# A change to a kernel

A Trainium2 kernel in raw Bass. Each change is traced through the code before it is run; then its result is given, and at the end why.

## The inputs

From the reference program:

~~~python
kernel_name = 'mk_decoder_postln_d1_seqx_r4_000eb5'
~~~

The reference program's inputs, by name, type and shape:

~~~text
x: float32 [1, 2048, 256]
ctx_1024: float32 [1, 1601, 256]
L0_attn_Wq: float32 [256, 512]
L0_attn_Wk: float32 [256, 512]
L0_attn_Wv: float32 [256, 512]
L0_attn_Wo: float32 [512, 256]
L0_attn_bo: float32 [256]
L0_xattn_Wq: float32 [256, 256]
L0_xattn_bq: float32 [256]
L0_xattn_Wk: float32 [256, 256]
L0_xattn_bk: float32 [256]
L0_xattn_Wv: float32 [256, 256]
L0_xattn_bv: float32 [256]
L0_xattn_Wo: float32 [256, 256]
L0_xattn_bo: float32 [256]
L0_ffn_gate_w: float32 [16, 256]
L0_ffn_w1: float32 [16, 128, 256]
L0_ffn_w3: float32 [16, 128, 256]
L0_ffn_w2: float32 [16, 256, 128]
L0_ffn_sw1: float32 [128, 256]
L0_ffn_sw3: float32 [128, 256]
L0_ffn_sw2: float32 [256, 128]
~~~

## The kernel

This version passes the check below. Parts that the changes do not touch are left out, as marked.

~~~python
from contextlib import ExitStack
import concourse.bass as bass
from concourse import mybir
F32 = mybir.dt.float32
BF16 = mybir.dt.bfloat16
F32R = mybir.dt.float32r
I32 = mybir.dt.int32
U32 = mybir.dt.uint32
ALU = mybir.AluOpType
ACT = mybir.ActivationFunctionType
X = mybir.AxisListType.X
XY = mybir.AxisListType.XY
P = 128
SEQ, DIM = 2048, 256
KEYS = 1601
TILES = SEQ // P
CHUNK = 512
CHUNKS = SEQ // CHUNK
TPC = CHUNK // P
DK = DIM // P
S_HEADS, S_DH = 8, 64
S_HID = S_HEADS * S_DH
SF = S_HID // P
S_SCALE = S_DH ** -0.5
C_HEADS, C_DH = 16, 16
C_SCALE = C_DH ** -0.5
GROUP = 4
GROUPS = C_HEADS // GROUP
KT = -(-KEYS // P)
LASTK = KEYS - (KT - 1) * P
VW = P // GROUP
SPLIT = 3
LEVELS = 2
SROWS = SPLIT * C_DH
# ... lines 35 to 37 left out
SIDES = 2
HALF = P // SIDES
PAIRS = GROUP // SIDES
MAIN = KEYS // CHUNK
REST = -(-(KEYS - MAIN * CHUNK) // 2) * 2
PIECES = MAIN + 1
# ... lines 44 to 51 stand in the diff
MOVE_DEN_AT = 7
DEN = CHUNK * GROUP // P
EXPERTS, HID, TOPK = 16, 128, 4
FFN = EXPERTS + 1
W_PARTS = DK + 1
GATE_FIRST = (CHUNKS - 1) * TPC
EPS = 1e-5
BATCHES = 2
TOKEN_TILES = (GATE_FIRST, TILES - GATE_FIRST)
FIRST_TOKEN = (0, GATE_FIRST)
# ... lines 62 to 66 left out
STAGE_BATCH = (0, 0, 0, 1)
# ... lines 68 to 70 left out
STAGE_HALF = tuple(n // 2 for n in STAGE_TILES)
# ... lines 72 to 88 left out
def krows(kt):
    return P if kt < KT - 1 else LASTK
# ... lines 91 to 95 left out
def decoder_layer(nc, a, out):
    with ExitStack() as ctx:
        def sb(name, shape, dt=F32):
            return ctx.enter_context(nc.sbuf_tensor(name, shape, dt))
        def sem(name):
            return ctx.enter_context(nc.semaphore(name))
# ... lines 102 to 111 left out
        def bank(n, w=1):
            return psum[:, n * CHUNK:(n + w) * CHUNK]
        NUM_BANK = 3
        x_rows = sb("x_rows", [P, TILES, ROW])
        x_sb = x_rows[:, :, 0:DIM]
# ... lines 117 to 119 left out
        ident = sb("ident", [P, P])
        half_neg = sb("half_neg", [P, TPC])
        stats = sb("stats", [P, TPC, 6])
        meanvar = sb("meanvar", [P, TPC, 2])
        var_eps = sb("var_eps", [P, TPC])
        rstd = sb("rstd", [P, TPC])
        bq_c = sb("bq_c", [P, DK])
# ... lines 127 to 133 left out
        bo_row, bv_row, boc_row = rows[:, 0, :], rows[:, 1, :], rows[:, 2, :]
# ... lines 135 to 145 left out
        before = sb("before", [P, P], F32R)
# ... lines 147 to 152 left out
        KW, VALS = C_HEADS // SIDES * KEYS, KT * C_HEADS * VW
        region1 = as_written.enter_context(nc.sbuf_tensor("region1", [P, KW + VALS], F32))
        ekT = region1[:, 0:SF * SEQ].rearrange("p (f n) -> p f n", f=SF)
        xk = region1[:, SF * SEQ:SF * SEQ + DK * S_HID].rearrange("p (k n) -> p k n", k=DK)
        vals = region1[:, KW:KW + VALS].rearrange("p (g t h w) -> p g t h w", g=GROUPS, t=KT, h=GROUP)
        region2 = as_written.enter_context(nc.sbuf_tensor("region2", [P, (3 * GROUP + 4 * PAIRS) * CHUNK], F32))
        def r2(at, n):
            return region2[:, at:at + n]
        ek = r2(0, TILES * CHUNK).rearrange("p (t n) -> p t n", t=TILES)
# ... lines 162 to 171 stand in the diff
        as_written.close()
        for_experts = ExitStack()
        w_all = for_experts.enter_context(
            nc.sbuf_tensor("w_all", [P, (EXPERTS + W_GAP) * W_PARTS, DIM], F32))
        sums = for_experts.enter_context(nc.sbuf_tensor("sums", [P, TILES, DIM], F32))
        given = for_experts.enter_context(nc.sbuf_tensor("given", [P, G_SLOTS, TOPK, DIM], F32))
        for_experts.close()
        kstack = sb("kstack", [P, C_HEADS // SIDES, KEYS], F32R)
        sb("place_of_vals_and_prob", [P, VALS + 3 * GROUP * CHUNK])
        qstack = sb("qstack", [P, 4, PAIRS, CHUNK], F32R)
        in_attention = ExitStack()
        xT = in_attention.enter_context(nc.sbuf_tensor("xT", [P, DK, SEQ], F32))
        region3 = in_attention.enter_context(nc.sbuf_tensor("region3", [P, R3], F32))
        def r3(at, n):
            return region3[:, at:at + n]
        wq_s, wk_s, wv_s = (r3(1024 * n, 1024).rearrange("p (k n) -> p k n", k=DK) for n in range(3))
        wo_s = r3(3072, 1024).rearrange("p (f n) -> p f n", f=SF)
        fold = r3(4096, 1024).rearrange("p (f n) -> p f n", f=SF)
# ... lines 190 to 195 stand in the diff
        den_c = sb("den_c", [P, DK, CHUNK])
        x2T = sb("x2T", [P, DK, CHUNK])
        w_shared = sb("w_shared", [P, W_PARTS, DIM])
        x_in = sb("x_in", [P, X_SLOTS, ROW])
        xT_in = sb("xT_in", [P, 3, DIM])
# ... lines 201 to 204 left out
        y_out = sb("y_out", [P, Y_SLOTS, DIM])
# ... lines 206 to 220 left out
        kc_ready, kc_copied, k_split, k_written, k_stacked, vc_ready, vc_copied, vals_ready, ones_written = sems(
            "kc_ready", "kc_copied", "k_split", "k_written", "k_stacked", "vc_ready", "vc_copied", "vals_ready",
            "ones_written")
        zeros_written, k_cleared, q_cleared = sems("zeros_written", "k_cleared", "q_cleared")
        (q_ready, q_centred, q_exp, qn_ready, qT_ready, qT_copied, y_ready, y_read, b_var, b_rstd,
         x1_ready, x1T_ready, x1T_copied, qp_ready, qf_copied, q_split, q_written) = sems(
# ... lines 227 to 229 left out
        q_stacked = sems(*(f"q_stacked{g}" for g in range(GROUPS)))
# ... lines 231 to 238 left out
        cleared_rows, sorted_cleared, x1_biased = sems("cleared_rows", "sorted_cleared", "x1_biased")
# ... lines 240 to 258 left out
        CHUNK_STEPS = GROUPS * KT
# ... lines 260 to 263 left out
        for c in range(CHUNKS - 1):
            first = CHUNK_STEPS * (c + 1)
# ... lines 266 to 277 left out
        for step in range(STEPS):
            STEP_SLOT.append(STEP_SLOT[-1] + GROUP + (step in EXTRA))
        def slot(s, j):
            return STEP_SLOT[s] + j
        LAST_GROUP = KT * (CHUNKS * GROUPS - 1)
        WIDE_FROM = STEP_SLOT[LAST_GROUP]
        WIDE_RING = tuple((WIDE_FROM + k) % 3 for k in range(3)) + (4, 5, 6, 7)
        assert units_until(LAST_GROUP - 3) == CHUNKS * GROUPS * UNITS
# ... lines 286 to 288 left out
            return bank(WIDE_RING[(n - WIDE_FROM) % len(WIDE_RING)])
        def emptied(s, j):
            return slot(s, j) + 1
        def extra_slot(what, arg):
# ... lines 293 to 299 stand in the diff
        for i in range(-AHEAD, len(WORK) + BEHIND):
            if i in LAST:
                IN_TURN.append(LAST[i])
            if i + AHEAD < len(WORK):
# ... lines 304 to 311 left out
        SCATTER_AT = {37 + 2 * k: divmod(k, TPC) for k in range(TOPK * TPC)}
        SORT_AT = {}
        for stage, first, pace in ((0, 114, 2), (1, 166, 1.5), (2, 196, 0.75)):
# ... lines 315 to 334 left out
        def _(sp):
            for n in range(CHUNKS):
                sp.dma_start(xT[:, :, n * CHUNK:(n + 1) * CHUNK],
                             a["xT"][:, n * CHUNK:(n + 1) * CHUNK].rearrange("(k p) n -> p k n", p=P)).then_inc(ld_xT[n], 16)
            sp.dma_start(ctxT, a["ctxT"].rearrange("(k p) n -> p k n", p=P)).then_inc(ld_ctx, 16)
            sp.dma_start(wk_c, a["L0_xattn_Wk"].rearrange("(k p) n -> p k n", p=P)).then_inc(ld_ctx, 16)
            sp.dma_start(x_sb[:, :, :], a["x"].rearrange("(t p) n -> p t n", p=P)).then_inc(ld_x, 16)
# ... lines 342 to 345 left out
            for row, name in ((bo_row, "L0_attn_bo"), (bv_row, "L0_xattn_bv"), (boc_row, "L0_xattn_bo")):
                sp.dma_start(row[:, :], a[name].rearrange("(a n) -> a n", a=1).broadcast_to([P, DIM])).then_inc(ld_bias, 16)
            sp.dma_start(bq_c[:, :], a["bq2"]).then_inc(ld_bias, 16)
# ... lines 349 to 357 left out
            for side in range(SIDES):
                sp.dma_start(kstack[HALF * side + SROWS:HALF * side + MROW, :, :].bitcast(F32).rearrange("r h n -> r (h n)"),
                             zeros_d.rearrange("(o a) b -> o (a b)", o=1)[:, 0:KW].broadcast_to([MROW - SROWS, KW])
                             ).then_inc(k_cleared, 16)
                row = HALF * side + MROW
                sp.dma_start(kstack[row:row + 1, :, :].bitcast(F32).rearrange("o h n -> o (h n)"),
                             ones_d.rearrange("(o a) b -> o (a b)", o=1)[:, 0:KW]).then_inc(k_stacked, 16)
            for f in range(DK):
                sp.wait_ge(k_split, f + 1)
                for k in range(LEVELS):
                    sp.dma_start(kparts_d[k, f * P:(f + 1) * P, :], kpart[:, k, f].bitcast(F32)).then_inc(k_written, 16)
# ... lines 369 to 398 left out
            def stack_max(G):
                sp.wait_ge(neg_ready, G + 1)
                if G >= 2:
                    sp.wait_ge(max_stacked, 16 * SIDES * (G - 1))
                sp.dma_start(max_d[G % 2].rearrange("w (a q) -> a w q", q=VW), negT[:, G % 2, :]).then_inc(max_written, 16)
                sp.wait_ge(max_written, 16 * (G + 1))
                for side in range(SIDES):
                    row = HALF * side + MROW
                    sp.dma_start(
                        qstack[row:row + 1, buffer(G), :, :].bitcast(F32).rearrange("o p n -> o (p n)"),
                        max_d[G % 2].rearrange("(o s w) n -> o s (w n)", o=2, s=SIDES)[0:1, side]).then_inc(max_stacked, 16)
            def move_num(G):
                c, g = divmod(G, GROUPS)
                k, first = divmod(g * GROUP * C_DH, P)
# ... lines 413 to 419 left out
                for h in range(GROUP):
                    sp.dma_start(num_c[first + C_DH * h:first + C_DH * (h + 1), k, :],
                                 numT[VW * h:VW * h + C_DH, :]).then_inc(num_moved, 16)
            def move_den(G):
                k, first = divmod(G % GROUPS * GROUP * C_DH, P)
# ... lines 425 to 433 left out
            for c in range(CHUNKS):
                sp.wait_ge(q_split, c + 1)
                sp.dma_start(qparts_d[:, :, c * CHUNK:(c + 1) * CHUNK].rearrange("k (f p) n -> p (k f) n", p=P),
                             qpart.bitcast(F32).rearrange("p k (f n) -> p (k f) n", f=DK)).then_inc(q_written, 16)
                if c == 0:
                    sp.wait_ge(q_written, 16)
# ... lines 440 to 456 left out
            def load_tile(i):
                kind, v = WORK[i]
                if kind == "expert":
                    b = int(v >= FIRST_SLOT[1])
                    if v in FIRST_SLOT:
                        for stage in range(STAGES):
                            if STAGE_BATCH[stage] == b:
                                for half in range(2):
                                    sp.wait_ge(scattered[stage][half], 16 * TOPK * STAGE_HALF[stage])
# ... lines 466 to 477 left out
                at = (t - FIRST_TOKEN[b]) * P * TOPK
                sp.dma_start(given[:, t % G_SLOTS, :, :],
                             given_d[b][at:at + P * TOPK, :].rearrange("(p j) n -> p j n", j=TOPK)
                             ).then_inc(ld_given[t % G_SLOTS], 16)
# ... lines 482 to 489 stand in the diff
                    stack_queries(G + 3)
                if kt == MOVE_NUM_AT and G >= 1:
                    move_num(G - 1)
                if kt == MOVE_DEN_AT and G >= 1:
                    move_den(G - 1)
                if kt == STACK_MAX_AT and G + 1 < CHUNKS * GROUPS:
                    stack_max(G + 1)
# ... lines 497 to 500 left out
                if s == KT + 6:
# ... lines 502 to 505 left out
                if s in LOADS_AT:
                    e = LOADS_AT[s]
                    if e < BELOW:
                        sp.wait_ge(ring_full, emptied(KT * G - 1, GROUP - 1))
                    else:
                        sp.wait_ge(pv_done, KT * (CHUNKS * GROUPS - 2))
# ... lines 512 to 530 left out
        def _(pool):
            k = [0]
            def link(ins):
                k[0] += 1
                ins.then_inc(pool_step, 1)
                pool.wait_ge(pool_step, k[0])
            pool.memset(context, 0.0).then_inc(zeros_ready, 1)
# ... lines 538 to 561 left out
            pool.memset(region1[:, KW:KW + VALS].rearrange("p (n w) -> p n w", w=VW)[:, :, C_DH:VW], 1.0).then_inc(zeros_ready, 1)
            for t in range(TILES):
                pool.tensor_tensor(x_sb[:, t, :], x_sb[:, t, :], bo_row[:, :], ALU.add).then_inc(x_biased, 1)
            def inverse_deviation(var, done, t, w):
                pool.wait_ge(var, t + 1)
                at = t % TPC if w == 1 else 0
                pool.tensor_tensor(rstd[:, at:at + w], var_eps[:, at:at + w], half_neg[:, 0:w],
                                   ALU.pow).then_inc(done, 1)
            def mark(stage, half, j):
                n = STAGE_HALF[stage]
                at = STAGE_FIRST[stage] + half * n
                first = at - FIRST_TOKEN[STAGE_BATCH[stage]]
                if j >= 1:
                    pool.wait_ge(scattered[stage][half], 16 * j * n)
# ... lines 576 to 578 left out
            def scatter(stage, half, t, j):
                pool.indirect_dma_start(out=sorted_d[STAGE_BATCH[stage]][:, :],
                                        out_offset=bass.IndirectOffsetOnAxis(ap=slots[:, t, j:j + 1], axis=0),
                                        in_=x_rows[:, t, :], in_offset=None).then_inc(scattered[stage][half], 16)
            def sort_row(stage, j, t):
                half, first = divmod(t, STAGE_HALF[stage])
# ... lines 585 to 587 left out
                if first == 0:
                    mark(stage, half, j)
                scatter(stage, half, STAGE_FIRST[stage] + t, j)
            def give(i):
                kind, v = WORK[i]
                if kind == "expert":
                    pool.wait_ge(y_copied, v + 1)
                    pool.indirect_dma_start(
                        out=given_d[int(v >= FIRST_SLOT[1])][:, :],
                        out_offset=bass.IndirectOffsetOnAxis(
                            ap=x_in[:, v % X_SLOTS, DIM:DIM + 1].bitcast(I32), axis=0),
                        in_=y_out[:, v % Y_SLOTS, :], in_offset=None).then_inc(y_stored[v % Y_SLOTS], 16)
            def inverse_variance(t):
# ... lines 601 to 619 stand in the diff
                      base=TOKEN_TILES[0] * P * TOPK, channel_multiplier=1).then_inc(cleared_rows, 2)
            def divide(c, k):
                pool.wait_ge(den_moved, 16 * (GROUPS * c + GROUPS // DK * (k + 1)))
                pool.wait_ge(num_moved, 16 * GROUP * (GROUPS * c + GROUPS // DK * (k + 1)))
                if c >= 1 and k == 0:
                    pool.wait_ge(ring_full, extra_slot("proj", (c - 1, TPC - 1)) + 1)
                pool.tensor_tensor(attnT[:, k, :], num_c[:, k, :], den_c[:, k, :], ALU.mult).then_inc(attn_ready, 1)
            def add_attention(c, t):
                at = TPC * c + t
                pool.wait_ge(ring_read, extra_slot("proj", (c, t)) + 1)
                pool.tensor_tensor(x_sb[:, at, :], proj[:, t, :], x_sb[:, at, :], ALU.add).then_inc(co_read, 1)
            def normalise(c):
                pool.wait_ge(c_rstd, c + 1)
                for t in range(TPC):
                    at = TPC * c + t
                    pool.tensor_scalar(x_sb[:, at, :], x_sb[:, at, :], meanvar[:, t, 0:1], rstd[:, t:t + 1],
                                       ALU.subtract, ALU.mult).then_inc(x2_ready, 1)
# ... lines 637 to 667 left out
            t, half = TILES - 1, TOPK // 2
# ... lines 669 to 674 left out
            pool.tensor_tensor(sums[:, t, :], mine[:, 0, :], sums[:, t, :], ALU.add).then_inc(last_combined, 1)
# ... lines 676 to 678 left out
        def _(act):
            act.dma_start(wk_s, a["L0_attn_Wk"].rearrange("(k p) n -> p k n", p=P)).then_inc(ld_wk, 16)
            for f in range(SF):
                act.wait_ge(kmax_ready, f + 1)
                act.activation(ekT[:, f, :], bank(4 * (f % 2), 4), ACT.Exp, bias=nkmax[:, f:f + 1],
                               accum_out=ksum[:, f:f + 1]).then_inc(k_exp, 1)
            for t in range(TILES):
                act.wait_ge(ekT_ready, t + 1)
                act.activation(ek[:, t, :], bank(4 + t % 2), ACT.Copy).then_inc(ek_copied, 1)
            act.wait_ge(xk_ready, 1)
# ... lines 689 to 729 stand in the diff
                    act.wait_ge(den_in, 16 * G)
                    act.wait_ge(num_moved, 16 * GROUP * G)
                act.activation(numT[:, :], bank(NUM_BANK), ACT.Copy).then_inc(num_copied, 1)
            def copy_proj(c, t, n):
# ... lines 734 to 736 left out
                act.activation(proj[:, t, :], ring(n)[:, 0:DIM], ACT.Copy).then_inc(ring_read, 1)
            def copy_x2T(c, k, n):
# ... lines 739 to 741 left out
                act.activation(x2T[:, k, :], ring(n), ACT.Copy).then_inc(ring_read, 1)
            def copy_logits(c, half, n):
                act.wait_ge(ring_full, n + 1)
                at = TPC * c + 2 * half
                act.activation(logits[:, at:at + 2, :].rearrange("p t e -> p (t e)"),
                               ring(n)[:, 0:2 * EXPERTS], ACT.Copy).then_inc(ring_read, 1)
            def copy_rank(stage, n):
# ... lines 749 to 752 left out
                act.activation(rank[:, 0:w, :].rearrange("p t e -> p (t e)"),
                               ring(n)[:, 0:w * EXPERTS], ACT.Copy).then_inc(ring_read, 1)
# ... lines 755 to 758 left out
            def last_x2T(k):
                act.wait_ge(x2T_ready, k + 1)
                act.activation(x2T[:, k, :], turn_bank("x2T", k), ACT.Copy).then_inc(x2T_copied, 1)
            def last_logits():
                act.wait_ge(logits_ready, 1)
                act.activation(logits[:, GATE_FIRST:TILES, :].rearrange("p t e -> p (t e)"),
                               turn_bank("logits", 0)[:, 0:TPC * EXPERTS], ACT.Copy).then_inc(logits_copied, 1)
            def last_rank():
                act.wait_ge(rank_ready, 1)
                act.wait_ge(slots_ready, STAGES - 1)
                act.activation(rank[:, 0:TPC + 1, :].rearrange("p t e -> p (t e)"),
                               turn_bank("rank", 0)[:, 0:(TPC + 1) * EXPERTS], ACT.Copy).then_inc(rank_copied, 1)
            def copy_rows(i):
# ... lines 772 to 774 left out
                act.activation(xT_in[:, i % 3, :], turn_bank("tile", i)[:, 0:DIM], ACT.Copy).then_inc(xT_copied, 1)
# ... lines 776 to 780 left out
            def copy_act(i):
# ... lines 782 to 784 left out
                act.activation(actT[:, i % 2, :], bank(i % 2)[:, 0:P], ACT.Copy).then_inc(actT_copied, 1)
            def take_out(i):
                kind, v = WORK[i]
                if kind == "expert":
                    act.wait_ge(y_done, i + 1)
                    if v >= Y_SLOTS:
# ... lines 791 to 801 stand in the diff
                    if j == (2 if s >= LAST_GROUP else 1):
                        if kt == 1 and G >= 1:
                            copy_num(G - 1)
# ... lines 805 to 808 left out
                n = slot(s, GROUP)
                if what == "proj":
                    copy_proj(*arg, n)
                elif what == "x2T":
                    copy_x2T(*arg, n)
                elif what == "logits":
# ... lines 815 to 839 left out
        def _(pe):
# ... lines 841 to 885 left out
            for f in range(SF):
# ... lines 887 to 891 left out
            cross_keys(1, 3)
            pe.wait_ge(ctx_copied, 2)
            for j in range(SF):
# ... lines 895 to 900 stand in the diff
            def max_unit(u):
                G, p, qt, n = unit(u)
                g = G % GROUPS
# ... lines 904 to 911 stand in the diff
                for at, t in enumerate(tiles):
                    for side in range(SIDES):
                        rows_of = slice(HALF * side, HALF * side + MROW)
                        mm = pe.matmul(bank(unit_bank(u) + side)[:, at * w:(at + 1) * w],
# ... lines 916 to 988 stand in the diff
                    pe.wait_ge(ring_read, n - len(WIDE_RING) + 1)
                elif k >= 3:
                    pe.wait_ge(max_read, CHUNKS * GROUPS * UNITS)
                elif n >= 3:
                    pe.wait_ge(ring_read, n - 2)
            def scores(s, j):
                G, kt = divmod(s, KT)
                g, r = G % GROUPS, krows(kt)
                n = slot(s, j)
                if kt == 0 and j == 0:
                    pe.wait_ge(max_stacked, 16 * SIDES * (G + 1))
                ring_free(n)
                p, side = divmod(j, SIDES)
# ... lines 1002 to 1004 left out
            def weigh(s, half):
# ... lines 1006 to 1008 left out
                if half == 0:
                    pe.wait_ge(ring_read, emptied(s, GROUP - 1))
# ... lines 1011 to 1017 left out
            def weigh_whole(s):
                G, kt = divmod(s, KT)
                g, r = G % GROUPS, krows(kt)
                pe.wait_ge(ring_read, emptied(s, GROUP - 1))
# ... lines 1022 to 1143 left out
            def turn_act(i):
# ... lines 1145 to 1147 left out
                pe.transpose(bank(i % 2)[:, 0:P], act_h[:, i % 2, :], ident[:, :]).then_inc(actT_ready, 1)
            def outer(i):
# ... lines 1150 to 1156 left out
                pe.matmul(bank(2 + i % 2)[:, 0:DIM], actT[:, i % 2, :], part_of(kind, v, DK),
                          start=True, stop=True).then_inc(y_done, 1)
            def behind_scores(s):
                what, arg = EXTRA.get(s, (None, None))
                n = slot(s, GROUP)
                if what == "proj":
                    out_proj(*arg, n)
                elif what == "x2T":
                    turn_x2(*arg, n)
                elif what == "logits":
                    gate_logits(*arg, n)
                elif what == "rank":
                    ring_free(n)
# ... lines 1170 to 1177 stand in the diff
                    weigh(s - 2, 0)
                for u in units[0:1]:
                    max_unit(u)
                scores(s, 0)
# ... lines 1182 to 1184 left out
                for u in units[1:]:
                    max_unit(u)
# ... lines 1187 to 1199 left out
            pe.wait_ge(max_read, CHUNKS * GROUPS * UNITS)
            for i in range(-AHEAD, len(WORK) + BEHIND):
# ... lines 1202 to 1220 left out
                if i == 2:
                    pe.wait_ge(num_copied, CHUNKS * GROUPS)
# ... lines 1223 to 1225 left out
        def _(dve):
            n = [0]
            def link(ins):
                n[0] += 1
                ins.then_inc(vec_step, 1)
                dve.wait_ge(vec_step, n[0])
            dve.memset(attnT[:, 0, :], 0.0).then_inc(idle_ready, 1)
            for f in range(SF):
                dve.wait_ge(kT_ready, f + 1)
                dve.tensor_reduce(nkmax[:, f:f + 1], bank(4 * (f % 2), 4), X, ALU.max, negate=True).then_inc(kmax_ready, 1)
            dve.wait_ge(k_exp, SF)
            link(dve.reciprocal(krec[:, :], ksum[:, :]))
            dve.wait_ge(ctx_ready, 1)
            dve.wait_ge(zeros_ready, 1)
            for half in (0, S_DH):
                dve.tensor_copy(context[half:half + S_DH, :, half:half + S_DH],
                                bank(4)[half:half + S_DH, :].rearrange("p (f n) -> p f n", f=SF)
                                [:, :, half:half + S_DH]).then_inc(ctx_copied, 1)
            dve.wait_ge(fold_ready, 1)
            for j in range(SF):
# ... lines 1246 to 1257 stand in the diff
            qmax = [small[:, 32 * b:32 * b + S_HEADS] for b in range(2)]
            qsum = [small[:, 32 * b + 8:32 * b + 8 + S_HEADS] for b in range(2)]
            qrec = [small[:, 32 * b + 16:32 * b + 16 + S_HEADS] for b in range(2)]
            def heads(ap):
                return ap.rearrange("p (h d) -> p h d", h=S_HEADS)
            def spread(ap):
                return ap.rearrange("p (h o) -> p h o", o=1).broadcast_to([P, S_HEADS, S_DH])
            def read_max(u):
                G, p, qt, n = unit(u)
                dve.wait_ge(max_scores, u + 1)
                both = bank(unit_bank(u), SIDES).rearrange("p (b n) -> p b n", b=SIDES)
                if qt is None:
                    dve.tensor_reduce(mpart[:, G % 2, :, :, p, n].rearrange("p t b -> p b t"),
                                      both[:, :, 0:TPC * REST].rearrange("p b (t n) -> p b t n", t=TPC),
# ... lines 1272 to 1296 stand in the diff
                        dve.wait_ge(q_centred, i - 1)
                        dve.wait_ge(qn_ready, i - 1)
# ... lines 1299 to 1323 stand in the diff
                                       mpart[:, G % 2].rearrange("p t s h n -> p t (s h) n"), X, ALU.max, negate=True))
                if G >= 2:
                    dve.wait_ge(max_written, 16 * (G - 1))
                dve.transpose(negT[:, G % 2, :], negmax[:, G % 2, :]).then_inc(neg_ready, 1)
            def invert(G):
                dve.wait_ge(den_in, 16 * (G + 1))
                dve.reciprocal(den[:, G % 2, :], den[:, G % 2, :]).then_inc(den_ready, 1)
            def divide_last():
                k = DK - 1
                dve.wait_ge(den_moved, 16 * CHUNKS * GROUPS)
                dve.wait_ge(num_moved, 16 * GROUP * CHUNKS * GROUPS)
                dve.tensor_tensor(attnT[:, k, :], num_c[:, k, :], den_c[:, k, :], ALU.mult).then_inc(last_attn_ready, 1)
            def add_attention(c, t):
# ... lines 1337 to 1343 left out
                dve.tensor_tensor(x_sb[:, at, :], change, x_sb[:, at, :], ALU.add).then_inc(co_read, 1)
# ... lines 1345 to 1348 left out
            def normalise(c, rsig, done):
                dve.wait_ge(rsig, c + 1)
                for t in range(TPC):
                    dve.tensor_scalar(x_sb[:, TPC * c + t, :], x_sb[:, TPC * c + t, :], meanvar[:, t, 0:1],
                                      rstd[:, t:t + 1], ALU.subtract, ALU.mult).then_inc(done, 1)
            def add_eps(sig):
                dve.tensor_scalar(var_eps[:, :], meanvar[:, :, 1], EPS, None, ALU.add).then_inc(sig, 1)
            def wide(ap, n):
                return ap.rearrange("p (t o) -> p t o", o=1).broadcast_to([P, n, EXPERTS])
            def gate_centre(c):
# ... lines 1359 to 1366 left out
                dve.tensor_tensor(work, logits[:, lo:hi, :], wide(one, n), ALU.subtract).then_inc(gate_centred, 1)
# ... lines 1368 to 1375 left out
            def gate_top(c):
                for t in range(TPC * c, TPC * (c + 1)):
                    ins = dve.max(top8[:, t, :], probs[:, t, :])
                link(ins)
            def gate_which(c):
                for t in range(TPC * c, TPC * (c + 1)):
                    ins = dve.max_index(which8[:, t, :], top8[:, t, :], probs[:, t, :])
# ... lines 1383 to 1474 left out
            def tile_owners(b):
                n = SLOT_TILES[b]
                first, other = who[:, 0, 0:n], who[:, 1, 0:n]
# ... lines 1478 to 1505 left out
            def combine(t):
                n = t % G_SLOTS
                half = TOPK // 2
# ... lines 1509 to 1675 left out
~~~

## The check

Each version is built for the chip and then run in the instruction-level simulator with its race detector on. The run must end, and the outputs must be finite and agree with the reference within bounds. A version can fail by a data race, a semaphore race, a deadlock, NaN or inf, wrong values, a read of memory that it has not written, or a refusal by the build. The simulator fills memory that was never written with NaN and refuses most reads of bytes that still belong to an earlier tile.

## Change 1, to the kernel above

~~~diff
--- before.py
+++ after.py
@@ -44,8 +44,12 @@
 UNITS = TPC * PAIRS * MAIN + PAIRS
 PER_STEP = UNITS // KT
 LEAD = KT + 2
-FIRST_UNIT_AT = TILES + 7
-UNITS_IN_LOOP = TILES + 13 - FIRST_UNIT_AT
+FRONT = TILES + 8
+TURN_Q, ATTEND, TURN_X = 1, 3, 5
+QUERIES_AT = 9
+FIRST_UNIT_AT = 14
+UNITS_IN_LOOP = 2 * (FRONT - FIRST_UNIT_AT)
+ONE_PAIR = 6
 STACK_MAX_AT = 11
 MOVE_NUM_AT = 3
 INVERT_AT = 6
@@ -162,10 +166,6 @@
         context = r2(TILES * CHUNK, SF * P).rearrange("p (f n) -> p f n", f=SF)
         kf = r2(0, DK * KEYS).rearrange("p (f n) -> p f n", f=DK)
         kpart = r2(DK * KEYS, LEVELS * DK * KEYS).bitcast(F32R).rearrange("p (k f n) -> p k f n", k=LEVELS, f=DK)
-        qexp = r2(0, 2 * S_HID).rearrange("p (b n) -> p b n", b=2)
-        qnorm = r2(1024, 2 * S_HID).rearrange("p (b n) -> p b n", b=2)
-        qsT = r2(2048, 2 * S_HID).rearrange("p (b n) -> p b n", b=2)
-        resid = r2(3072, 2 * DIM).rearrange("p (b n) -> p b n", b=2)
         qf = r2(3584, DK * CHUNK)
         qpart = r2(4608, LEVELS * DK * CHUNK).bitcast(F32R).rearrange("p (k n) -> p k n", k=LEVELS)
         prob = r2(0, 3 * GROUP * CHUNK).rearrange("p (b h n) -> p b h n", b=3, h=GROUP)
@@ -190,6 +190,8 @@
         ctxT = r3(5120, DK * KEYS).rearrange("p (k n) -> p k n", k=DK)
         wq_c, wk_c, wv_c = (r3(5120 + DK * KEYS + 512 * n, 512).rearrange("p (k n) -> p k n", k=DK)
                             for n in range(3))
+        qexp, qnorm, qsT = (r3(1024 * n, 2 * S_HID).rearrange("p (b n) -> p b n", b=2) for n in range(1, 4))
+        resid = r3(5120 + DK * KEYS + 512, 2 * DIM).rearrange("p (b n) -> p b n", b=2)
         in_attention.close()
         proj = sb("proj", [P, TPC, DIM])
         num_c = sb("num_c", [P, DK, CHUNK])
@@ -293,7 +295,18 @@
             step = next(k for k, v in EXTRA.items() if v == (what, arg))
             return slot(step, GROUP)
         def unit_bank(u):
-            return (4, 6)[u % 2]
+            if u < ONE_PAIR:
+                return 6
+            return (0 if u < UNITS else 4, 6)[u % 2]
+        def vals_bank(t):
+            return (2 if t < 5 else 6) + t % 2
+        def vals_at(i):
+            return [t for t in (2 * i + 1, 2 * i + 2) if t < KT]
+        def queries_at(i):
+            c, f = divmod(i - QUERIES_AT, TPC)
+            return [(c, f)] if 0 <= c < CHUNKS and f < DK else []
+        def units_at(i):
+            return [2 * (i - FIRST_UNIT_AT) + n for n in range(2)] if i >= FIRST_UNIT_AT else [None, None]
         LAST = {6: ("proj", 0), 8: ("proj", 1), 10: ("proj", 2), 12: ("proj", 3), 16: ("x2T", 0), 17: ("x2T", 1),
                 20: ("logits", 0), 29: ("rank", 0)}
         IN_TURN = []
@@ -482,8 +495,8 @@
             def store_row(t):
                 sp.wait_ge(out_ready, t + 1)
                 sp.dma_start(out[t * P:(t + 1) * P, :], sums[:, t, :]).then_inc(out_written, 16)
+            stack_max(0)
             stack_queries(GROUPS - 1)
-            stack_max(0)
             for s in range(STEPS):
                 G, kt = divmod(s, KT)
                 if kt == 0 and 1 <= G and G + 3 < CHUNKS * GROUPS:
@@ -601,19 +614,35 @@
                 k = t % TPC
                 pool.wait_ge(d_var, t + 1)
                 pool.tensor_tensor(rstd[:, k:k + 1], var_eps[:, k:k + 1], half_neg[:, 0:1], ALU.pow).then_inc(d_rstd, 1)
-            for t in range(TILES):
-                inverse_deviation(b_var, b_rstd, t, 1)
-            for t in range(TILES):
-                pool.wait_ge(x1T_ready, t + 1)
-                pool.tensor_tensor(x_sb[:, t, :], x_sb[:, t, :], boc_row[:, :], ALU.add).then_inc(x1_biased, 1)
-            pool.wait_ge(zeros_ready, 2)
-            for t in range(KT):
+            def add_value_bias(t):
                 r = krows(t)
                 pool.wait_ge(vc_copied, t + 1)
                 pool.tensor_tensor(vals[0:r, :, t, :, 0:C_DH], vals[0:r, :, t, :, 0:C_DH],
                                    bv_row[0:r, :].rearrange("p (g h d) -> p g h d", g=GROUPS, h=GROUP),
                                    ALU.add).then_inc(vals_ready, 1)
-            pool.wait_ge(qf_copied, DK * CHUNKS)
+            pool.wait_ge(zeros_ready, 2)
+            for i in range(FRONT):
+                t = i - 4
+                if 0 <= t < TILES:
+                    pool.wait_ge(b_rstd, t + 1)
+                    pool.tensor_scalar(x_sb[:, t, :], resid[:, t % 2, :], meanvar[:, t % TPC, 0:1],
+                                       rstd[:, t % TPC:t % TPC + 1], ALU.subtract, ALU.mult).then_inc(x1_ready, 1)
+                for c, f in queries_at(i - 1):
+                    if f == DK - 1:
+                        pool.wait_ge(qf_copied, 2 * DK * (c + 1))
+                        if c >= 1:
+                            pool.wait_ge(q_written, 16 * c)
+                        pool.tensor_tensor(qpart[:, 1, :], qf, qpart[:, 0, :].bitcast(F32), ALU.subtract).then_inc(q_split, 1)
+                t = i - TURN_X - 1
+                if 0 <= t < TILES:
+                    pool.wait_ge(x1T_ready, t + 1)
+                    pool.tensor_tensor(x_sb[:, t, :], x_sb[:, t, :], boc_row[:, :], ALU.add).then_inc(x1_biased, 1)
+                if 0 <= i - 3 < TILES:
+                    inverse_deviation(b_var, b_rstd, i - 3, 1)
+                for t in (2 * i, 2 * i + 1):
+                    if t < KT:
+                        add_value_bias(t)
+            pool.wait_ge(qf_copied, 2 * DK * CHUNKS)
             pool.wait_ge(vc_copied, KT)
             link(pool.memset(x_in[:, :, :], 0.0))
             pool.iota(x_in[:, :, DIM:DIM + 1].bitcast(I32).rearrange("p t o -> p (t o)"), pattern=[[P, X_SLOTS]],
@@ -689,41 +718,49 @@
             for k in range(DK):
                 act.activation(xk[:, k, :], bank(6 + k), ACT.Copy).then_inc(xk_copied, 1)
             act.wait_ge(ld_bias, 16 * 7)
-            for f in range(DK):
+            def copy_keys(f):
                 act.wait_ge(kc_ready, f + 1)
                 act.activation(kf[:, f, :], psum[:, 4 * f * CHUNK:4 * f * CHUNK + KEYS], ACT.Identity,
                                bias=bk_c[:, f:f + 1]).then_inc(kc_copied, 1)
-            for i in range(TILES + 13):
+            def copy_values(t):
+                r = krows(t)
+                act.wait_ge(vc_ready, t + 1)
+                act.activation(vals[0:r, :, t, :, 0:C_DH],
+                               bank(vals_bank(t))[0:r, 0:DIM].rearrange("p (g h d) -> p g h d", g=GROUPS, h=GROUP),
+                               ACT.Copy).then_inc(vc_copied, 1)
+            copy_keys(0)
+            for i in range(FRONT):
+                for c, f in queries_at(i - 1):
+                    act.wait_ge(qp_ready, DK * c + f + 1)
+                    if c == 0:
+                        act.wait_ge(k_written, 16 * LEVELS * DK)
+                    elif f == 0:
+                        act.wait_ge(q_split, c)
+                        act.wait_ge(q_written, 16 * c)
+                    half = slice(f * CHUNK, (f + 1) * CHUNK)
+                    act.activation(qpart[:, 0, half], bank(5), ACT.Identity, bias=bq_c[:, f:f + 1]).then_inc(qf_copied, 1)
+                    act.activation(qf[:, half], bank(5), ACT.Identity, bias=bq_c[:, f:f + 1]).then_inc(qf_copied, 1)
+                if i == 0:
+                    copy_values(0)
+                for t in vals_at(i):
+                    copy_values(t)
                 if i < TILES:
                     act.wait_ge(q_centred, i + 1)
                     act.activation(qexp[:, i % 2, :], qexp[:, i % 2, :], ACT.Exp).then_inc(q_exp, 1)
-                t = i - 2
+                if i == 0:
+                    copy_keys(1)
+                t = i - TURN_X
+                if 0 <= t < TILES:
+                    act.wait_ge(x1T_ready, t + 1)
+                    act.activation(xT[:, :, t * P:(t + 1) * P],
+                                   bank(4)[:, 0:DK * P].rearrange("p (k n) -> p k n", k=DK),
+                                   ACT.Copy).then_inc(x1T_copied, 1)
+                t = i - TURN_Q
                 if 0 <= t < TILES:
                     act.wait_ge(qT_ready, t + 1)
                     if t >= 2:
                         act.wait_ge(y_ready, t - 1)
-                    act.activation(qsT[:, t % 2, :], bank(2 + t % 2), ACT.Copy).then_inc(qT_copied, 1)
-                t = i - 6
-                if 0 <= t < TILES:
-                    act.wait_ge(x1T_ready, t + 1)
-                    act.activation(xT[:, :, t * P:(t + 1) * P],
-                                   bank(5)[:, 0:DK * P].rearrange("p (k n) -> p k n", k=DK),
-                                   ACT.Copy).then_inc(x1T_copied, 1)
-                t = i - TILES
-                if 0 <= t < KT:
-                    r = krows(t)
-                    act.wait_ge(vc_ready, t + 1)
-                    act.activation(vals[0:r, :, t, :, 0:C_DH],
-                                   bank(t % 2)[0:r, 0:DIM].rearrange("p (g h d) -> p g h d", g=GROUPS, h=GROUP),
-                                   ACT.Copy).then_inc(vc_copied, 1)
-                if (i - 11) % TPC == 0 and 0 <= (i - 11) // TPC < CHUNKS:
-                    c = (i - 11) // TPC
-                    act.wait_ge(qp_ready, c + 1)
-                    if c >= 1:
-                        act.wait_ge(q_split, c)
-                    for f in range(DK):
-                        act.activation(qf[:, f * CHUNK:(f + 1) * CHUNK], bank(6 + f), ACT.Identity,
-                                       bias=bq_c[:, f:f + 1]).then_inc(qf_copied, 1)
+                    act.activation(qsT[:, t % 2, :], bank(2), ACT.Copy).then_inc(qT_copied, 1)
             def copy_num(G):
                 act.wait_ge(pv_done, KT * (G + 1))
                 if G >= 1:
@@ -791,11 +828,14 @@
                         act.wait_ge(y_stored[v % Y_SLOTS], 16 * (v // Y_SLOTS))
                     act.activation(y_out[:, v % Y_SLOTS, :], bank(2 + i % 2)[:, 0:DIM], ACT.Copy,
                                    scale=x_in[:, v % X_SLOTS, DIM + 1:DIM + 2]).then_inc(y_copied, 1)
-            act.wait_ge(q_written, 16 * CHUNKS)
             for s in range(STEPS):
                 G, kt = divmod(s, KT)
                 c, at = divmod(s, CHUNK_STEPS)
                 rows_of = krows(kt)
+                if s == 1:
+                    act.wait_ge(q_split, CHUNKS)
+                if s == 2:
+                    act.wait_ge(q_written, 16 * CHUNKS)
                 if s >= 3:
                     act.wait_ge(pv_done, s - 2)
                 for j in range(GROUP):
@@ -895,6 +935,26 @@
                 mm = pe.matmul(bank(4 + j // 2)[:, (j % 2) * DIM:(j % 2 + 1) * DIM], context[:, j, :],
                                wo_s[:, j, :], start=True, stop=True)
             mm.then_inc(fold_ready, 1)
+            def query(i):
+                if i >= 2:
+                    pe.wait_ge(q_centred, i - 1)
+                for k in range(DK):
+                    mm = pe.matmul(bank(i % 2), xT[:, k, i * P:(i + 1) * P], wq_s[:, k, :],
+                                   start=(k == 0), stop=(k == DK - 1))
+                mm.then_inc(q_ready, 1)
+            def value(t):
+                if t >= 2:
+                    pe.wait_ge(vc_copied, t - 1)
+                if t == 5:
+                    pe.wait_ge(kc_copied, 2)
+                r = krows(t)
+                for k in range(DK):
+                    mm = pe.matmul(bank(vals_bank(t))[0:r, 0:DIM], ctxT[:, k, t * P:t * P + r], wv_c[:, k, :],
+                                   start=(k == 0), stop=(k == DK - 1))
+                mm.then_inc(vc_ready, 1)
+            pe.wait_ge(kc_copied, 1)
+            value(0)
+            query(0)
             pe.wait_ge(fold_copied, 1)
             cross_keys(1, 0)
             cross_keys(1, 1).then_inc(kc_ready, 1)
@@ -904,8 +964,19 @@
                 if u % UNITS == 0:
                     pe.wait_ge(q_stacked[g], 16 * SPLIT * SIDES * (G // GROUPS + 1))
                     pe.wait_ge(q_cleared, 16 * SIDES * (1 if G < GROUPS - 1 else 2))
-                if u >= 2:
+                if u == 0:
+                    pe.wait_ge(vc_copied, KT)
+                    pe.wait_ge(k_stacked, 16 * (SPLIT + 1) * SIDES)
+                    pe.wait_ge(k_cleared, 16 * SIDES)
+                elif u < ONE_PAIR:
+                    pe.wait_ge(max_read, u)
+                else:
                     pe.wait_ge(max_read, u - 1)
+                if u == ONE_PAIR:
+                    pe.wait_ge(q_centred, TILES)
+                if u == UNITS:
+                    pe.wait_ge(x1T_copied, TILES)
+                    pe.wait_ge(qf_copied, 2 * DK * CHUNKS)
                 tiles = range(TPC) if qt is None else (qt,)
                 w = REST if qt is None else CHUNK
                 keys = slice(KEYS - REST, KEYS) if qt is None else slice(n * CHUNK, (n + 1) * CHUNK)
@@ -916,73 +987,56 @@
                                        qstack[rows_of, buffer(G), p, t * P:(t + 1) * P],
                                        kstack[rows_of, g * PAIRS + p, keys], start=True, stop=True)
                 mm.then_inc(max_scores, 1)
-            pe.wait_ge(kc_copied, 1)
-            for i in range(TILES + 13):
-                if i < TILES:
-                    if i >= 2:
-                        pe.wait_ge(q_centred, i - 1)
-                    for k in range(DK):
-                        mm = pe.matmul(bank(i % 2), xT[:, k, i * P:(i + 1) * P], wq_s[:, k, :],
-                                       start=(k == 0), stop=(k == DK - 1))
-                    mm.then_inc(q_ready, 1)
-                t = i - 2
-                if 0 <= t < TILES:
-                    pe.wait_ge(qn_ready, t + 1)
-                    if t >= 2:
-                        pe.wait_ge(qT_copied, t - 1)
-                    for f in range(SF):
-                        mm = pe.transpose(bank(2 + t % 2)[:, f * P:(f + 1) * P],
-                                          qnorm[:, t % 2, f * P:(f + 1) * P], ident[:, :])
-                    mm.then_inc(qT_ready, 1)
-                t = i - 3
+            for i in range(FRONT):
+                first, second = units_at(i)
+                if first is not None:
+                    max_unit(first)
+                if 0 < i < TILES:
+                    query(i)
+                t = i - ATTEND
                 if 0 <= t < TILES:
                     pe.wait_ge(qT_copied, t + 1)
                     if t == 0:
-                        pe.wait_ge(kc_copied, 2)
-                    if t >= 1:
+                        pe.wait_ge(vc_copied, 4)
+                    else:
                         pe.wait_ge(y_read, t)
                     for f in range(SF):
-                        mm = pe.matmul(bank(4)[:, 0:DIM], qsT[:, t % 2, f * P:(f + 1) * P], fold[:, f, :],
+                        mm = pe.matmul(bank(3)[:, 0:DIM], qsT[:, t % 2, f * P:(f + 1) * P], fold[:, f, :],
                                        start=(f == 0), stop=(f == SF - 1))
                     mm.then_inc(y_ready, 1)
-                t = i - 6
+                t = i - TURN_X
                 if 0 <= t < TILES:
                     pe.wait_ge(x1_ready, t + 1)
-                    if t >= 1:
+                    if t == 0:
+                        pe.wait_ge(kc_copied, 2)
+                    else:
                         pe.wait_ge(x1T_copied, t)
                     for k in range(DK):
-                        mm = pe.transpose(bank(5)[:, k * P:(k + 1) * P], x_sb[:, t, k * P:(k + 1) * P], ident[:, :])
+                        mm = pe.transpose(bank(4)[:, k * P:(k + 1) * P], x_sb[:, t, k * P:(k + 1) * P], ident[:, :])
                     mm.then_inc(x1T_ready, 1)
-                if (i - 10) % TPC == 0 and 0 <= (i - 10) // TPC < CHUNKS:
-                    c = (i - 10) // TPC
+                for t in vals_at(i):
+                    value(t)
+                t = i - TURN_Q
+                if 0 <= t < TILES:
+                    pe.wait_ge(qn_ready, t + 1)
+                    if t == 0:
+                        pe.wait_ge(vc_copied, 5)
+                    else:
+                        pe.wait_ge(qT_copied, t)
+                    for f in range(SF):
+                        mm = pe.transpose(bank(2)[:, f * P:(f + 1) * P],
+                                          qnorm[:, t % 2, f * P:(f + 1) * P], ident[:, :])
+                    mm.then_inc(qT_ready, 1)
+                if second is not None:
+                    max_unit(second)
+                for c, f in queries_at(i):
                     pe.wait_ge(x1T_copied, TPC * (c + 1))
-                    if c >= 1:
-                        pe.wait_ge(qf_copied, DK * c)
-                    for f in range(DK):
-                        for k in range(DK):
-                            mm = pe.matmul(bank(6 + f), wq_c[:, k, f * P:(f + 1) * P],
-                                           xT[:, k, c * CHUNK:(c + 1) * CHUNK], start=(k == 0), stop=(k == DK - 1))
+                    if c + f >= 1:
+                        pe.wait_ge(qf_copied, 2 * (DK * c + f))
+                    for k in range(DK):
+                        mm = pe.matmul(bank(5), wq_c[:, k, f * P:(f + 1) * P],
+                                       xT[:, k, c * CHUNK:(c + 1) * CHUNK], start=(k == 0), stop=(k == DK - 1))
                     mm.then_inc(qp_ready, 1)
-                t = i - TILES
-                if 0 <= t < KT:
-                    if t == 0:
-                        pe.wait_ge(q_centred, TILES)
-                    if t >= 2:
-                        pe.wait_ge(vc_copied, t - 1)
-                    r = krows(t)
-                    for k in range(DK):
-                        mm = pe.matmul(bank(t % 2)[0:r, 0:DIM], ctxT[:, k, t * P:t * P + r], wv_c[:, k, :],
-                                       start=(k == 0), stop=(k == DK - 1))
-                    mm.then_inc(vc_ready, 1)
-                if i >= FIRST_UNIT_AT:
-                    u = i - FIRST_UNIT_AT
-                    if u == 0:
-                        pe.wait_ge(k_stacked, 16 * (SPLIT + 1) * SIDES)
-                        pe.wait_ge(k_cleared, 16 * SIDES)
-                        pe.wait_ge(y_read, TILES)
-                    if u == 1:
-                        pe.wait_ge(qf_copied, DK * CHUNKS)
-                    max_unit(u)
             def ring_free(n):
                 k = n - WIDE_FROM
                 if k >= len(WIDE_RING):
@@ -1170,8 +1224,9 @@
                     ranks(arg[1], ring(n)).then_inc(ring_full, 1)
             for u in range(UNITS_IN_LOOP, units_until(-1)):
                 max_unit(u)
-            pe.wait_ge(vc_copied, KT)
             pe.wait_ge(vals_ready, KT)
+            pe.wait_ge(y_read, TILES)
+            pe.wait_ge(max_read, UNITS)
             for s in range(LAST_GROUP):
                 units = list(range(units_until(s - 1), units_until(s)))
                 if s >= 2:
@@ -1246,12 +1301,13 @@
                 ins = dve.tensor_scalar(fold[:, j, :], bank(4 + j // 2)[:, (j % 2) * DIM:(j % 2 + 1) * DIM],
                                         krec[:, j:j + 1], S_SCALE, ALU.mult, ALU.mult)
             ins.then_inc(fold_copied, 1)
-            for f in range(DK):
+            def split_keys(f):
                 dve.wait_ge(kc_copied, f + 1)
                 link(dve.tensor_scalar(kpart[:, 0, f, :], kf[:, f, :], C_SCALE, None, ALU.mult))
-                ins = dve.scalar_tensor_tensor(out=kpart[:, 1, f, :], in0=kf[:, f, :], scalar=C_SCALE,
-                                               in1=kpart[:, 0, f, :].bitcast(F32), op0=ALU.mult, op1=ALU.subtract)
-                ins.then_inc(k_split, 1)
+                dve.scalar_tensor_tensor(out=kpart[:, 1, f, :], in0=kf[:, f, :], scalar=C_SCALE,
+                                         in1=kpart[:, 0, f, :].bitcast(F32), op0=ALU.mult,
+                                         op1=ALU.subtract).then_inc(k_split, 1)
+            split_keys(0)
             def norm_stats(r, at, last, signal):
                 link(dve.bn_stats(stats[:, at, :], r))
                 link(dve.bn_aggr(meanvar[:, at, :], stats[:, at, :]))
@@ -1272,25 +1328,10 @@
                                       X, ALU.max).then_inc(max_read, 1)
                 else:
                     dve.tensor_reduce(mpart[:, G % 2, qt, :, p, n], both, X, ALU.max).then_inc(max_read, 1)
-            for i in range(TILES + 13):
-                t = i - 4
-                if 0 <= t < TILES:
-                    dve.wait_ge(y_ready, t + 1)
-                    dve.wait_ge(x_biased, t + 1)
-                    if t == 0:
-                        dve.wait_ge(k_written, 16 * LEVELS * DK)
-                    if t >= 2:
-                        dve.wait_ge(x1_ready, t - 1)
-                    dve.tensor_tensor(resid[:, t % 2, :], bank(4)[:, 0:DIM], x_sb[:, t, :], ALU.add).then_inc(y_read, 1)
-                    dve.wait_ge(y_read, t + 1)
-                    norm_stats(resid[:, t % 2, :], t % TPC, None, None)
-                    dve.tensor_scalar(var_eps[:, t % TPC:t % TPC + 1], meanvar[:, t % TPC, 1:2], EPS, None,
-                                      ALU.add).then_inc(b_var, 1)
-                t = i - 5
-                if 0 <= t < TILES:
-                    dve.wait_ge(b_rstd, t + 1)
-                    dve.tensor_scalar(x_sb[:, t, :], resid[:, t % 2, :], meanvar[:, t % TPC, 0:1],
-                                      rstd[:, t % TPC:t % TPC + 1], ALU.subtract, ALU.mult).then_inc(x1_ready, 1)
+            for i in range(FRONT):
+                first, second = units_at(i)
+                if first is not None:
+                    read_max(first)
                 if i < TILES:
                     dve.wait_ge(q_ready, i + 1)
                     if i >= 2:
@@ -1299,25 +1340,29 @@
                     link(dve.tensor_reduce(qmax[i % 2], heads(bank(i % 2)), X, ALU.max))
                     dve.tensor_tensor(heads(qexp[:, i % 2, :]), heads(bank(i % 2)), spread(qmax[i % 2]),
                                       ALU.subtract).then_inc(q_centred, 1)
-                t = i - 1
+                t = i - 3
                 if 0 <= t < TILES:
-                    dve.wait_ge(q_exp, t + 1)
-                    link(dve.tensor_reduce(qsum[t % 2], heads(qexp[:, t % 2, :]), X, ALU.add))
-                    link(dve.reciprocal(qrec[t % 2], qsum[t % 2]))
+                    dve.wait_ge(y_ready, t + 1)
+                    dve.wait_ge(x_biased, t + 1)
                     if t >= 2:
-                        dve.wait_ge(qT_ready, t - 1)
-                    dve.tensor_tensor(heads(qnorm[:, t % 2, :]), heads(qexp[:, t % 2, :]), spread(qrec[t % 2]),
+                        dve.wait_ge(x1_ready, t - 1)
+                    dve.tensor_tensor(resid[:, t % 2, :], bank(3)[:, 0:DIM], x_sb[:, t, :], ALU.add).then_inc(y_read, 1)
+                    dve.wait_ge(y_read, t + 1)
+                    norm_stats(resid[:, t % 2, :], t % TPC, None, None)
+                    dve.tensor_scalar(var_eps[:, t % TPC:t % TPC + 1], meanvar[:, t % TPC, 1:2], EPS, None,
+                                      ALU.add).then_inc(b_var, 1)
+                if second is not None:
+                    read_max(second)
+                if i == 3:
+                    split_keys(1)
+                if i < TILES:
+                    dve.wait_ge(q_exp, i + 1)
+                    link(dve.tensor_reduce(qsum[i % 2], heads(qexp[:, i % 2, :]), X, ALU.add))
+                    link(dve.reciprocal(qrec[i % 2], qsum[i % 2]))
+                    if i >= 2:
+                        dve.wait_ge(qT_ready, i - 1)
+                    dve.tensor_tensor(heads(qnorm[:, i % 2, :]), heads(qexp[:, i % 2, :]), spread(qrec[i % 2]),
                                       ALU.mult).then_inc(qn_ready, 1)
-                if (i - 12) % TPC == 0 and 0 <= (i - 12) // TPC < CHUNKS:
-                    c = (i - 12) // TPC
-                    if c == CHUNKS - 1:
-                        for u in range(UNITS_IN_LOOP):
-                            read_max(u)
-                    dve.wait_ge(qf_copied, DK * (c + 1))
-                    if c >= 1:
-                        dve.wait_ge(q_written, 16 * c)
-                    link(dve.tensor_copy(qpart[:, 0, :], qf))
-                    dve.tensor_tensor(qpart[:, 1, :], qf, qpart[:, 0, :].bitcast(F32), ALU.subtract).then_inc(q_split, 1)
             def finish_max(G):
                 dve.wait_ge(max_read, UNITS * (G + 1))
                 link(dve.tensor_reduce(negmax[:, G % 2, 0:TPC * GROUP].rearrange("p (h t) -> p t h", t=TPC),
~~~

### Trace

1. Hunks in order.
   - Constants: FRONT = 24, TURN_Q/ATTEND/TURN_X = 1/3/5, QUERIES_AT = 9, FIRST_UNIT_AT = 14, UNITS_IN_LOOP = 20 (was 6).
   - `qexp`, `qnorm`, `qsT` and `resid` move from region2 to region3.
   - Helpers: `unit_bank`, `vals_bank`, `vals_at`, `queries_at`, `units_at`.
   - SP: `stack_max(0)` goes ahead of `stack_queries(GROUPS - 1)`.
   - Pool: one loop for x1 normalise, query low part, bias adds, deviations and value bias; `qf_copied` doubles.
   - ACT: keys, values, both query copies and transposes reordered; the `q_written` wait moves to s == 2.
   - PE: `value(0)` and `query(0)` precede `fold_copied`; new loop order and banks; new waits before scores.
   - DVE: `split_keys`, shorter loop, interleaved `read_max`.

2. Region3 offsets. `wq_s` 0..1023, `wk_s` from 1024, `wv_s` from 2048, `wo_s` from 3072, `fold` 4096..5119, `ctxT` 5120..8321, `wq_c` 8322..8833, `wk_c` 8834..9345, then `wv_c`. qexp, qnorm and qsT cover `wk_s`, `wv_s` and `wo_s`; resid covers exactly `wk_c`. qexp is first written after `q_ready` 1, and `query(0)` follows the fold matmuls on PE, where matmuls complete in order. The self-attention weights appear to have no later reader. resid is first written after `y_ready` 1, behind the last `cross_keys`. `wq_s`, `wq_c`, `wv_c` and `ctxT` stay intact.

3. Later tenants of that place. proj, num_c, den_c and x2T fill xT's 4096 floats; w_shared takes region3 0..767; x_in starts at 768 and may reach qexp. Pool's memset of x_in waits `qf_copied, 2 * DK * CHUNKS` = 16. That needs `qp_ready` 8, hence x1T_copied 16, x1_ready 16 and so every qexp, qnorm, qsT and resid access. The chain covers the new tenants. Hidden loads into this place cannot be checked.

4. Region2. kf 0..3201, kpart 3202..9605, qf 3584..4607, qpart 4608..6655. qstack begins at 6144, so qpart's last 512 floats share its first place. The separate second `q_cleared` for G = 3 and the late `stack_queries(3)` suggest that place is group 3's; `buffer` is not printed, and the layout is unchanged. The new writer of qf/qpart waits `k_written, 16 * LEVELS * DK` = 64 at c == 0, so kpart has been read. Prob slots: s=0 is 0..2047, s=1 is 2048..4095 (touches qf), s=2 is 4096..6143 (touches qpart). The waits `q_split, CHUNKS` at s == 1 and `q_written` 64 at s == 2 match. Slot 0 meets only kf, whose split lies before the DVE maxima that scores depend on.

5. Banks for values. vals_bank gives 2,3,2,3,2 for t = 0..4, then 7,6,7,... from t = 5. kc_copied 1 frees 0..3 before `value(0)`. `value(5)` waits kc_copied 2, freeing 4..7. Each t waits vc_copied t-1, so the value two earlier is out. Bank 2's first transpose waits vc_copied 5; bank 3's first attend waits vc_copied 4. Both counts are exact. Bank 4 waits kc_copied 2, then x1T_copied t. Bank 5 first serves queries at i = 9, behind that kc_copied wait on the same queue; afterwards it waits 2*(2c+f), both ACT reads.

6. Banks for maxima. UNITS = 4*2*3+2 = 26. Units 0..5 use 6,7 and wait max_read u, so a single pair is safe. Unit 0 waits vc_copied 13. Unit 6 (i = 17) takes 0,1 after q_centred 16. Unit 7 takes 6,7 with max_read 6, so unit 5 is read. Unit 8 waits 7. Unit 25 is on 6; unit 26 takes 4,5 after x1T_copied 16 and qf_copied 16; unit 27 waits 26. Scores use 0..2 and numerators 3: max_read 26 frees 0 and 1, y_read 16 frees 3, and PE's own last attend waited qT_copied 16, which frees 2. No bank collision appears.

7. Could the reordered queues lock at the start? ACT: copy_keys(0), values 0,1,2, exp 0, copy_keys(1). PE: value(0), query(0), wait fold_copied, keys 1, value(1), value(2). DVE reaches fold_copied without these, then split_keys(0) needs only kc_copied 1. ACT's wait for vc_ready 3 is met after PE passes fold_copied; PE needs only vc_copied 1 for value 2. No cycle. At PE i = 1, the transpose needs vc_copied 5 (ACT i = 1 top) and qn_ready 1 (DVE i = 0). At i = 2, value 5 needs kc_copied 2 from ACT i = 0.

8. Middle trip i = 14. PE unit 0 needs q_stacked[0], from SP after q_split 1, from Pool i = 11, from qf_copied 4 at ACT i = 11, from PE queries at i = 9 and 10. ACT i = 14 waits qp_ready 3, issued at PE i = 13 after x1T_copied 8 (ACT i = 12), plus q_split 1 and q_written 16. TURN_X t = 9 needs x1_ready 10 from Pool i = 13 top, which needs its own i = 12 and b_var 10 from DVE i = 12. DVE's second read_max needs PE's second unit, behind TURN_Q t = 13, which needs qn_ready 14 from DVE i = 13. Every edge points backwards or to an earlier place of the same trip.

9. Last trips. PE queries c = 3 at i = 21, 22 need x1T_copied 16 (ACT i = 20). ACT copies at 22, 23; Pool subtracts at 23 with qf_copied 16 and q_written 48. x1 t = 15 falls at Pool 19, its bias at 21. The 13 values end at i = 5 for PE and ACT, i = 6 for Pool. No count falls short.

10. Double buffers. qexp reuse waits qn_ready i-1; qnorm reuse waits qT_ready i-1; qsT waits y_ready t-1; resid waits x1_ready t-1. meanvar and var_eps slots return after four, behind that same wait. rstd is rewritten by Pool at trip t+7, after x1T_ready of t+1 was waited at t+6, so its reader is done. Pool's read of its own rstd waits b_rstd, as the Trainium skill's GPSIMD page asks when cores may differ.

11. Queries now split as ACT writing qpart[0] (F32R) and qf from the same PSUM plus bias, Pool subtracting. Values equal the former copy-and-subtract. Pool touches only SBUF; `tensor_scalar` with two [P,1] scalars is also what its `normalise` issues. Each q_written DMA is issued only after the next q_split, so 16*c cannot be met by mixed DMAs.

12. SP order. `stack_max(0)` needs neg_ready 1, from units 0..25, none of which uses group 3. Should units_until(-1) exceed 26, the surplus is group 1, stacked earlier. `stack_queries(3)` behind it starves nobody printed. DVE's reads from unit 20 onward are in left-out lines.

13. Are weights present for the early `value(0)`? The loads and waits for `wv_c` are left out. The wait kc_copied 1 still stands before it and passes through ACT's `ld_bias` 112; the removed loop had no load wait either. A different hidden chain through y_read cannot be excluded. bv_row is covered by the same ld_bias wait through vc_copied.

14. Weighing: no fault is found on printed lines. The riskiest new access is the x_in memset over qexp's place, closed by `pool.wait_ge(qf_copied, 2 * DK * CHUNKS)`. Remaining risk sits in hidden load waits and hidden uses of the doubled `qf_copied`. The forecast is that the version passes.

Verdict before the run: it passes the check (chance of passing: 85 in 100).

### Result

The version passed the check. It also gave the right result on a Trainium2 chip.

## Why change 1 passed

A near version deadlocked:

~~~text
DeadlockException: Deadlock detected!
simulate(): machine quiescent with 56 timeline(s) still parked — deadlock:
  core 0 I-1037: parked on SemWait { wait: SyncWait { sync_type: semaphore, id: 170, ant_name: Some("den_moved"), wait_mode: sem_ge_imm, wait_value: Some(32), wait_reg: None }, receive_overhead_ns: 8 }
  core 0 I-123: parked on SemWait { wait: SyncWait { sync_type: semaphore, id: 151, ant_name: Some("q_split"), wait_mode: sem_ge_imm, wait_value: Some(4), wait_reg: None }, receive_overhead_ns: 0 }
[cut]
~~~

From that version to this one:

~~~diff
--- before.py
+++ after.py
@@ -628,5 +628,5 @@
                     pool.tensor_scalar(x_sb[:, t, :], resid[:, t % 2, :], meanvar[:, t % TPC, 0:1],
                                        rstd[:, t % TPC:t % TPC + 1], ALU.subtract, ALU.mult).then_inc(x1_ready, 1)
-                for c, f in queries_at(i - 2):
+                for c, f in queries_at(i - 1):
                     if f == DK - 1:
                         pool.wait_ge(qf_copied, 2 * DK * (c + 1))
~~~

The riskiest place is the last trip of Pool's loop. `for i in range(FRONT)` stops at i = 23, and `queries_at(i)` gives a pair only through `divmod(i - QUERIES_AT, TPC)`. Its last useful argument is 22: 22 - 9 = 13, which is (3, 1). PE issues that product at i = 22 and ACT copies it at i = 23. With `for c, f in queries_at(i - 1):` Pool also meets it at i = 23, waits `qf_copied` 16 and `q_written` 48, subtracts, and raises `q_split` to 4 = CHUNKS.

With `queries_at(i - 2)` Pool would need i = 24. At i = 23 it sees (3, 0), and `if f == DK - 1` skips it, so `q_split` ends at 3. The near run's message shows I-123 parked on `q_split` 4. That is SP's `q_split, c + 1` at c = 3 or ACT's `act.wait_ge(q_split, CHUNKS)` at s == 1; the message names no engine. I-1037 on `den_moved` 32 is likely Pool's `divide(0, 0)`, since 16 * (GROUPS // DK) = 32: Pool had left the loop and waited on attention results that could not come.

The rule comes from the code's own counts: each skewed stage must reach its last item inside the shared trip range, or in code after the loop, as PE's max units from `UNITS_IN_LOOP` on do.

The trace in hindsight. The forecast was right. Step 9 decided it: it places PE's last queries at i = 21 and 22, ACT's copies at 22 and 23, and Pool's subtraction at 23, the last trip. It did not say that no trip was left to spare.

Steps 3, 4, 12 and 13 rested in part on left-out lines: loads into region3's place, `buffer`, DVE's maxima from unit 20 on, and the load of `wv_c`. The pass settles these in the simulator, and the chip's right result supports them there; the lines remain unseen.

To carry over. When a loop is re-timed so that stages trail each other by fixed trip offsets, put the last item's index through each engine's offset and check that it falls inside that engine's range, then compare the final semaphore count with the waits after the loop.
